# A change to a kernel

A Trainium2 kernel in raw Bass. Each change is traced through the code before it is run; then its result is given, and at the end why.

## The inputs

From the reference program:

~~~python
kernel_name = 'mk_pixart_seq_d4_seqx_r8_2205f4'
~~~

The reference program's inputs, by name, type and shape:

~~~text
x: float32 [32, 128, 128]
cond_1024: float32 [32, 128]
ctx_1024: float32 [32, 77, 128]
mask_BxS2_bf1: bool [32, 77]
mask_SxS_bk0: bool [128, 128]
L0_xcond_adaLN_W: float32 [128, 1152]
L0_xcond_adaLN_b: float32 [1152]
L0_xcond_norm1_w: float32 [128]
L0_xcond_qkv_W: float32 [128, 384]
L0_xcond_attn_out_W: float32 [128, 128]
L0_xcond_normc_w: float32 [128]
L0_xcond_cq_W: float32 [128, 128]
L0_xcond_ck_W: float32 [128, 128]
L0_xcond_cv_W: float32 [128, 128]
L0_xcond_co_W: float32 [128, 128]
L0_xcond_norm2_w: float32 [128]
L0_xcond_mlp_W1: float32 [128, 512]
L0_xcond_mlp_b1: float32 [512]
L0_xcond_mlp_W2: float32 [512, 128]
L0_xcond_mlp_b2: float32 [128]
L1_xcond_ln_gamma: float32 [128]
L1_xcond_ln_beta: float32 [128]
L1_xcond_Wq: float32 [128, 128]
L1_xcond_Wk: float32 [128, 128]
L1_xcond_Wv: float32 [128, 128]
L1_xcond_router_W: float32 [384, 3]
L1_xcond_router_b: float32 [3]
L1_xcond_e_w1: float32 [3, 384, 256]
L1_xcond_e_b1: float32 [3, 256]
L1_xcond_e_w2: float32 [3, 256, 128]
L1_xcond_e_b2: float32 [3, 128]
L1_xcond_gate_w1: float32 [384, 128]
L1_xcond_gate_b1: float32 [128]
L1_xcond_gate_w2: float32 [128, 128]
L1_xcond_gate_b2: float32 [128]
L1_xcond_out_w: float32 [128, 128]
L1_xcond_out_b: float32 [128]
L2_xcond_Wq: float32 [128, 128]
L2_xcond_bq: float32 [128]
L2_xcond_Wkv: float32 [128, 256]
L2_xcond_bkv: float32 [256]
L2_xcond_Wp: float32 [128, 128]
L2_xcond_bp: float32 [128]
L2_xcond_Wss_q: float32 [128, 256]
L2_xcond_bss_q: float32 [256]
L2_xcond_Wss_kv: float32 [128, 256]
L2_xcond_bss_kv: float32 [256]
L3_xcond_ln1_g: float32 [128]
L3_xcond_ln1_b: float32 [128]
L3_xcond_aff1_w: float32 [128, 256]
L3_xcond_aff1_b: float32 [256]
L3_xcond_ln2_g: float32 [128]
L3_xcond_ln2_b: float32 [128]
L3_xcond_aff2_w: float32 [128, 256]
L3_xcond_aff2_b: float32 [256]
L3_xcond_sa_qw: float32 [128, 128]
L3_xcond_sa_qb: float32 [128]
L3_xcond_sa_kw: float32 [128, 128]
L3_xcond_sa_kb: float32 [128]
L3_xcond_sa_vw: float32 [128, 128]
L3_xcond_sa_vb: float32 [128]
L3_xcond_sa_ow: float32 [128, 128]
L3_xcond_sa_ob: float32 [128]
L3_xcond_ca_qw: float32 [128, 128]
L3_xcond_ca_qb: float32 [128]
L3_xcond_ca_kw: float32 [128, 128]
L3_xcond_ca_kb: float32 [128]
L3_xcond_ca_vw: float32 [128, 128]
L3_xcond_ca_vb: float32 [128]
L3_xcond_ca_ow: float32 [128, 128]
L3_xcond_ca_ob: float32 [128]
L3_xcond_ffn_w1: float32 [128, 512]
L3_xcond_ffn_b1: float32 [512]
L3_xcond_ffn_w2: float32 [512, 128]
L3_xcond_ffn_b2: float32 [128]
~~~

## The kernel

This version passes the check below. Parts that the changes do not touch are left out, as marked.

~~~python
from contextlib import ExitStack
import numpy as np
import concourse.bass as bass
from concourse import mybir
F32 = mybir.dt.float32
F32R = mybir.dt.float32r
BF16 = mybir.dt.bfloat16
U8 = mybir.dt.uint8
U32 = mybir.dt.uint32
ALU = mybir.AluOpType
ACT = mybir.ActivationFunctionType
AX_X = mybir.AxisListType.X
B, S, D = 32, 128, 128
NH, HD = 16, 8
NG, NJ, TILE = 4, 4, 32
SK = 77
NE, RH, DFF = 3, 256, 512
# ... lines 18 to 21 left out
QUAD = 4
# ... lines 23 to 44 left out
NB = B // QUAD
# ... lines 46 to 54 left out
    def wait_ge(self, sem, value):
        if value > self.met.get(id(sem), 0):
            self.engine.wait_ge(sem, value)
            self.met[id(sem)] = value
# ... lines 59 to 68 left out
class Norm:
    def __init__(self, index, k, slot, kind, q):
        self.index, self.k, self.slot, self.kind, self.q, self.c = index, k, slot, kind, q, q % NB
# ... lines 72 to 92 left out
NORMS = norms()
NORM_OF = {(it.kind, it.q): it for it in NORMS}
NORM_AT = [{it.slot: it for it in NORMS if (it.q >= 2 * NB) == bool(phase)} for phase in range(2)]
BEFORE = {it.index: max([-1] + [o.index for o in NORMS if o.family == it.family and o.k == it.k - 1]) for it in NORMS}
BEFORE2 = {it.index: max([-1] + [o.index for o in NORMS if o.family == it.family and o.k == it.k - 2]) for it in NORMS}
A_NORMS = sum(it.q < 2 * NB for it in NORMS)
def slots_of(it):
    n, (lo, hi) = it.index - A_NORMS, (4 * q for q in PHASES[it.q >= 2 * NB])
    if 0 <= n < 4:
        return [lo - 16 + n // 2] * QUAD, lo - 16 + n // 2, (lo - 14, lo - 14, lo - 12, lo - 10)[n]
    if n in (4, 5):
        return [lo - 8] * QUAD, lo - 7, lo - 11 + n
    last = it.slot - (2 if it.family else 3)
    if last < lo + 3 or it.slot > hi:
        at = [last] * QUAD
    elif it.family:
        at = [last - 2 if it.kind == "l2k" else last - 1, last - 1, last, last]
    elif last < 4 * NB:
        at = [last - 1, last - 1, last, last]
    else:
        at = [last - 2, last, last, last]
    return at, it.slot - (1 if it.family else 2), it.slot - (2 if it.index == 1 else 1)
STATS_AT, ROOT_AT, XHAT_AT = ({} for _ in range(3))
for it_ in NORMS:
    stats_, root_, xhat_ = slots_of(it_)
    for slot_ in sorted(set(stats_)):
        seqs_ = [s_ for s_ in range(QUAD) if stats_[s_] == slot_]
        STATS_AT.setdefault((it_.q >= 2 * NB, slot_), []).append((it_, seqs_))
    ROOT_AT.setdefault((it_.q >= 2 * NB, root_), []).append(it_)
# ... lines 122 to 128 stand in the diff
PE_AT = {"live": 1, "ada0": 2, "ada1": 3, "kv": 4}
MODS = ["l2q", "l2k", "l3_1", "l3_2"]
FOLDS = ["l2", "l3s", "l3c"]
def gate_uses():
    uses = [(4 * (q + 2) + 2, q // NB, q % NB) for q in range(2 * NB)]
    uses += [(8 * NB + 2 * c + 3, 2, c) for c in range(NB)]
    return sorted(uses)
GATE_USES = gate_uses()
GATE_AT = {(g, c): k for k, (_, g, c) in enumerate(GATE_USES)}
def build(nc, a, out_x):
    with ExitStack() as ctx:
        def sb(name, shape, dt=F32):
            return ctx.enter_context(nc.sbuf_tensor(name, shape, dt))
        def psum(name, shape):
            return ctx.enter_context(nc.psum_tensor(name, shape, F32))
        def sem(name):
            return ctx.enter_context(nc.semaphore(name))
        gates_hbm = nc.dram_tensor("gates_hbm", (3, B, D), F32, kind="Internal").ap()
        x = sb("x", [S, B, D])
        ctxT = sb("ctxT", [D, B, SK])
        normT = sb("normT", [D, B, S])
        packs = {p: sb("pack_" + p, [128, PACK_COLS[p]]) for p in ("const", "cond", "w_l1")}
# ... lines 151 to 165 left out
        R = {name: rows_bc[:, k, :] for k, name in enumerate(ROWS)}
# ... lines 167 to 178 left out
        neg_kb = sb("neg_kb", [SK, B])
        live_diag = sb("live_diag", [B, B])
        live_bc = sb("live_bc", [128, B])
# ... lines 182 to 191 left out
        mv = [[sb(f"mv{f}{i}", [128, QUAD, 2]) for i in range(2)] for f in range(2)]
        logv = [sb(f"logv{f}", [128, QUAD]) for f in range(2)]
        rst = [[sb(f"rst{f}{i}", [128, QUAD]) for i in range(2)] for f in range(2)]
        xh = [sb(f"xh{f}", [128, QUAD, D]) for f in range(2)]
# ... lines 196 to 223 left out
        dve_setup, pe_setup, act_setup, pool_setup, pool_zeroed = (sem(s) for s in ("dve_setup", "pe_setup", "act_setup", "pool_setup", "pool_zeroed"))
        ln_bn, ln_stats, ln_log, ln_rstd = ([sem(f"{s}{f}") for f in range(2)] for s in ("ln_bn", "ln_stats", "ln_log", "ln_rstd"))
        ln_centred, ln_xhat, ln_turned, ln_scaled, ln_done = sem("ln_centred"), sem("ln_xhat"), sem("ln_turned"), sem("ln_scaled"), sem("ln_done")
# ... lines 227 to 255 left out
        def affine(it):
            seqs = slice(it.c * QUAD, (it.c + 1) * QUAD)
            if it.kind in ("l0", "l0c", "l0m"):
                i = ("l0", "l0c", "l0m").index(it.kind)
                ready, value = ((dve_setup, DVE_AT["l0A0"]), (dve_setup, DVE_AT["l0mod_live"]), (act_setup, ACT_AT["l0A2"]))[i]
# ... lines 261 to 268 left out
        def norm_source(it, s):
            if it.kind == "l2k":
                return ctx_of(NB + it.c)[:, s * D:(s + 1) * D]
            return x[:, it.c * QUAD + s, :]
# ... lines 273 to 303 left out
        def ctx_used(use):
            return (r_ev, use + 1) if use < NB else (ln_xhat, NORM_OF["l2k", 2 * NB + use - NB].index + 1)
        def gate_ready(g, c):
            return ld[f"g{GATE_AT[g, c] % 2}"], 16 * (GATE_AT[g, c] // 2 + 1)
        def gate_of(g, c):
            return g_bc[GATE_AT[g, c] % 2]
        def gate_used(k):
            _, g, c = GATE_USES[k]
            return (mlp_delta, c + 1) if g == 2 else (wo_read, g * NB + c + 1)
        def first_layer_at(t, hi):
            c, rest = divmod(t - 4 * hi, 2)
            return c if rest == 0 and 0 <= c < NB else None
        def folding_at(t, hi):
            return t - 4 * hi - 5 if 0 <= t - 4 * hi - 5 < FOLDING else None
        def second_layer_at(t, hi):
            c, rest = divmod(t - 4 * hi - 3, 2)
            return c if rest == 0 and 0 <= c < NB else None
        def k_bank(q):
            return quad_bank[:, :] if q else scores[:, 1, :]
        def rope_by_pool(q, which):
            return layer_of(q).rope and (q, which) != (0, 1)
        def mod_bank(c):
            return row_scores[:, 1, :] if c < 2 else scores[:, 0, :]
# ... lines 327 to 333 stand in the diff
            return ln_scaled, sum(not affine_by_act(o) for o in NORMS[:it.index + 1])
        def turned_in_quads(it):
            return not it.family or 0 < 4 * PHASES[it.q >= 2 * NB][1] - it.slot <= 5
        def turned_bank(it):
            return quad_bank[:, :] if turned_in_quads(it) else scores[:, 1, :]
        def out_bank(q):
            return scores[:, 1, :] if q + 2 in (2 * NB, 2 * NB + 1, NQ, NQ + 1) else quad_bank[:, :]
        def q_by_act(q):
            return NB <= q < 2 * NB or q >= 2 * NB + 1
        def first_quad(n):
            return any(4 * lo <= n < 4 * lo + 4 for lo, _ in PHASES)
        def from_end(n):
            return min(4 * hi - n for _, hi in PHASES if n < 4 * hi)
        def score_banks(n, h):
            return row_scores[:, :, :] if h and n % 2 and from_end(n) <= 5 else scores[:, 2 * h:2 * h + 2, :]
        def row_banks(n, h):
            return scores[:, 2:4, :] if h == 0 and first_quad(n) else row_scores[:, :, :]
        def row_banks_read(n, h):
            return max_done, 2 * n + h - (1 if first_quad(n) else 0)
        def k_ready(q):
            return (rope_done, 2 * q + 2) if layer_of(q).rope else (k_done, q - NB + 1)
        mask_f, mask_rc = p[0][:, 0:8, :], [p[0][:, NG * i:NG * (i + 1), :] for i in range(2)]
        lift_rc = [p[0][:, 8 + NG * i:8 + NG * (i + 1), :] for i in range(2)]
        live32, dead_bc = p[1][0:TILE, 6, :], p[1][:, 7, :]
        gates, gate_rows = p[1][0:B, 0:3, :], p[1][0:B, 3:6, :]
# ... lines 359 to 388 left out
        def tensor_program(e):
            w = Waits(e)
            def spread_live():
                w.wait_ge(ld["const"], 16)
                w.wait_ge(dve_setup, DVE_AT["live32"])
# ... lines 394 to 401 left out
            def gates_and_context():
                w.wait_ge(dve_setup, DVE_AT["live_diag"])
# ... lines 404 to 417 left out
            def turn_normed(it):
                w.wait_ge(ln_xhat, it.index + 1)
                for s in range(QUAD):
                    mm = e.transpose(turned_bank(it)[:, s * it.n:(s + 1) * it.n], xh[it.family][0:it.n, s, :],
# ... lines 422 to 428 left out
            def xn_ready(q):
# ... lines 430 to 432 left out
                else:
                    w.wait_ge(ln_done, NORM_OF[layer.name, q].index + 1)
# ... lines 435 to 442 left out
            def project_k(q, seqs=slice(0, QUAD)):
                layer = layer_of(q)
                at = slice(seqs.start * layer.nk, seqs.stop * layer.nk)
                if layer.name == "l2":
                    w.wait_ge(ln_done, NORM_OF["l2k", q].index + 1)
# ... lines 448 to 465 left out
            def mask_rows(n, h, opens):
                if layer_of(n // QUAD).mask == "qk":
                    w.wait_ge(dve_setup, DVE_AT["neg_qk"])
# ... lines 469 to 560 left out
            def first_layer(phase, c, hi, chunks=range(4)):
# ... lines 562 to 565 left out
                w.wait_ge(ln_done, NORM_OF[("l0m", "l3f")[phase], hi - NB + c].index + 1)
# ... lines 567 to 580 left out
            def attention(phase, first=-16, last=None):
                lo, hi = PHASES[phase]
                end = 4 * hi + TAIL if last is None else 4 * lo + last
                jobs, quads, norm_at = range(4 * lo, 4 * hi), range(lo, hi), NORM_AT[phase]
                def scores_read(t):
                    qi, cl = divmod(t, QUAD)
                    if t in norm_at and not turned_in_quads(norm_at[t]):
                        w.wait_ge(*turned_read(norm_at[t]))
# ... lines 589 to 592 left out
                def quads_read(t):
# ... lines 594 to 601 left out
                    if t in norm_at and turned_in_quads(norm_at[t]):
                        w.wait_ge(*turned_read(norm_at[t]))
# ... lines 604 to 647 left out
                for t in range(4 * lo + first, end):
# ... lines 649 to 661 left out
                        exact(t)
                        shift(t, 0)
                        if not is_wide(t):
                            shift(t, 1)
                    if is_wide(t):
                        quad_ahead(qi, cl)
                        shift(t, 1)
                    if t + 6 in jobs:
                        rows(t + 6, 0)
                    if masked:
                        mask_rows(t + 6, 0, False)
                        mask_scores(t, 1)
                        if cl == 3 and qi + 1 in quads:
                            w.wait_ge(nblk_done, qi + 2)
                    if masked or is_wide(t) and cl == 2:
                        quad_work(t, qi, cl)
                        if t - 1 in jobs:
                            weigh(t - 1)
                    else:
                        if t == 4 * hi:
                            first_layer(phase, 0, hi, range(2))
                        if t - 1 in jobs:
# ... lines 684 to 690 stand in the diff
                        quad_work(t, qi, cl)
                    if masked and cl == 2 and qi + 1 in quads:
                        turn_max(qi + 1)
                    if phase == 0 and last is None:
                        first_prototypes(t - 4 * hi)
                    if t == -11:
                        modulate(range(2, 9))
                    if t == -8:
                        gates_and_context()
                    if t == -7:
                        w.wait_ge(act_setup, ACT_AT["l0mod1"])
                        keep_busy(5, scores[:, 0, 0:128])
                    c = first_layer_at(t, hi)
                    if c is not None:
                        first_layer(phase, c, hi, range(0 if c else 2, 4))
                    if second_layer_at(t, hi) is not None:
                        second_layer(phase, second_layer_at(t, hi), hi)
                    if phase == 0 and folding_at(t, hi) is not None:
                        fold_weights(folding_at(t, hi))
            def first_prototypes(slot):
                if slot == 11:
                    w.wait_ge(exp_done, 16 * NB)
# ... lines 713 to 721 left out
                if slot == 15:
                    w.wait_ge(ln_done, A_NORMS)
# ... lines 724 to 766 left out
            def turn_nx(i):
                w.wait_ge(r_keys, i + 1)
                w.wait_ge(r_xhat, i + 1)
                for s in range(QUAD):
                    mm = e.transpose(bank_x[:, s * S:(s + 1) * S], xh[i % 2][:, s, :], ident)
# ... lines 772 to 813 left out
            def routed():
                w.wait_ge(mlp_act, 4 * NB)
                w.wait_ge(mlp_read, NB)
                for i in range(1, NB + 1):
# ... lines 818 to 843 left out
                        attention(1, -16, -12)
                    if last:
                        hidden_layer(c, 2)
                    if old:
                        expert_mix(m, 2)
                        expert_mix(m, 3)
                    if i == NB:
                        attention(1, -12, -10)
                    if last:
                        hidden_layer(c, 3)
                    if now:
                        turn_weights(i)
                    if last:
                        hidden_layer(c, 4)
                    if now:
                        evidence(i)
                    if last:
                        hidden_layer(c, 5)
                    if now:
                        evidence_logits(i)
                    if i == NB:
                        attention(1, -10, -8)
                    if last:
                        hidden_layer(c, 6)
                        if c == NB - 1:
                            w.wait_ge(ln_scaled, A_NORMS + 3)
                        gate_layer(c)
                    if i + 1 < NB:
                        project_keys(i + 1)
                attention(1, -8, -7)
                expert_mix(NB - 1, 0)
                w.wait_ge(h_z, HIDDEN * NB)
                w.wait_ge(g_z, NB)
                attention(1, -7, -5)
                expert_mix(NB - 1, 1)
                attention(1, -5, -4)
                expert_mix(NB - 1, 2)
                attention(1, -4, -3)
                expert_mix(NB - 1, 3)
                attention(1, -3, -2)
                w.wait_ge(m_done, QUAD * NB)
            def fold_weights(k):
                w.wait_ge(L("l1_qT"), 16)
                w.wait_ge(wo_read, 2 * NB - 2)
                w.wait_ge(ln_scaled, NORM_AT[0][8 * NB - 1].index + 1)
                w.wait_ge(fold_done, k)
                out = bank_x
                if k == 0:
                    w.wait_ge(fold_in, 1)
                    for c in range(6):
                        at = 2 * NE * RH + c * 128
                        e.matmul(out[:, c * B:(c + 1) * B], W["l1_w1"][:, at:at + 128], condT, start=True, stop=True)
                    e.matmul(out[:, 6 * B:7 * B], W["l1_gw1"][:, 2 * D:3 * D], condT, start=True, stop=True)
                    mm = e.matmul(out[:, 7 * B:(7 + NE) * B], W["ones"], router_in, start=True, stop=True)
                elif k == 1:
                    for c in range(4):
                        mm = e.matmul(out[:, c * D:(c + 1) * D], W["l1_w2T"][:, c * D:(c + 1) * D], W["l1_ow"],
                                      start=True, stop=True)
                elif k == 2:
                    for c in range(2):
                        e.matmul(out[:, c * D:(c + 1) * D], W["l1_w2T"][:, (4 + c) * D:(5 + c) * D], W["l1_ow"],
                                 start=True, stop=True)
                    mm = e.matmul(out[:, 2 * D:3 * D], W["l1_kT"], W["l1_qT"], start=True, stop=True)
                elif k == 3:
                    for c in range(NE):
                        mm = e.matmul(out[:, c * D:(c + 1) * D], b2_in[:, c, :], W["l1_ow"], start=True, stop=True)
                elif k == 4:
                    mm = e.matmul(out, W["l1_vT"], W["l1_w1"][:, NE * RH:NE * RH + 512], start=True, stop=True)
                else:
                    e.matmul(out[:, 0:256], W["l1_vT"], W["l1_w1"][:, NE * RH + 512:2 * NE * RH], start=True, stop=True)
# ... lines 914 to 919 left out
        def vector_program(e):
            w = Waits(e)
            def take_stats(it, seqs):
# ... lines 923 to 925 left out
                for s in seqs:
                    e.bn_stats(bn[f][0:it.n, s, :], norm_source(it, s)).then_inc(ln_bn[f], 1)
                w.wait_ge(ln_bn[f], QUAD * it.k + seqs[-1] + 1)
                w.wait_ge(ln_xhat, BEFORE2[it.index] + 1)
                for s in seqs:
                    e.bn_aggr(mv[f][it.k % 2][0:it.n, s, :], bn[f][0:it.n, s, :]).then_inc(ln_stats[f], 1)
            def setup_masks():
# ... lines 933 to 935 left out
                w.wait_ge(dve_setup, DVE_AT["mask_f"])
                e.tensor_reduce(live4[:, :], mask_rc[0], AX_X, ALU.max).then_inc(dve_setup, 1)
                w.wait_ge(dve_setup, DVE_AT["live4"])
                e.tensor_tensor(live32.rearrange("p (c s) -> p c s", c=NG), ident[0:TILE, 0:TILE].unsqueeze(1).to_broadcast([TILE, NG, TILE]),
                                live4[0:TILE, :].unsqueeze(2).to_broadcast([TILE, NG, TILE]), ALU.mult).then_inc(dve_setup, 1)
            def setup_rope():
                w.wait_ge(pe_setup, PE_AT["live"])
                for table, src in ((cos_live, W["rope_cos"]), (sin_live, W["rope_sin"])):
                    e.tensor_tensor(table[:, 0, :], av_bank[:, 0:S], src, ALU.mult).then_inc(dve_setup, 1)
                e.tensor_scalar(dead_bc, av_bank[:, 0:S], -1.0, 1.0, ALU.mult, ALU.add).then_inc(dve_setup, 1)
            def setup_modulation():
# ... lines 947 to 949 left out
                w.wait_ge(dve_setup, DVE_AT["l0mod0"])
                e.tensor_scalar(l0A[0][:, :], l0mod[:, 1, :], 1.0, W["l0_norm1"], ALU.add, ALU.mult).then_inc(dve_setup, 1)
            def setup_row_mask():
                e.tensor_scalar(dead4[:, :], live4[:, :], -1.0, 1.0, ALU.mult, ALU.add).then_inc(dve_setup, 1)
                w.wait_ge(dve_setup, DVE_AT["dead4"])
                e.tensor_tensor(lift_rc[0], mask_rc[0], dead4[:, :].unsqueeze(2).to_broadcast([128, NG, S]),
                                ALU.max).then_inc(dve_setup, 1)
                w.wait_ge(dve_setup, DVE_AT["lift_rows"])
                e.tensor_scalar(neg_qk[:, :, :], lift_rc[0], -1.0, -MASKED, ALU.add, ALU.mult).then_inc(dve_setup, 1)
            def setup_column_mask():
                w.wait_ge(dve_setup, DVE_AT["dead_bc"])
                e.tensor_tensor(lift_rc[1], mask_rc[1], dead_bc.unsqueeze(1).to_broadcast([128, NG, S]), ALU.max).then_inc(dve_setup, 1)
            def setup_context_mask():
                w.wait_ge(ld["mask_kv"], 16)
                e.tensor_copy(mk[:, :], mask_kv[:, :]).then_inc(dve_setup, 1)
                w.wait_ge(dve_setup, DVE_AT["mk"])
                e.tensor_reduce(live_b[:, :], mk[:, :], AX_X, ALU.max).then_inc(dve_setup, 1)
                w.wait_ge(dve_setup, DVE_AT["live_b"])
                e.tensor_scalar(dead_b[:, :], live_b[:, :], -1.0, 1.0, ALU.mult, ALU.add).then_inc(dve_setup, 1)
                w.wait_ge(dve_setup, DVE_AT["dead_b"])
                e.tensor_scalar(lift_b[:, :], mk[:, :], dead_b[:, 0:1], -1.0, ALU.max, ALU.add).then_inc(dve_setup, 1)
                w.wait_ge(dve_setup, DVE_AT["lift_b"])
                e.tensor_scalar(neg_bk[:, :], lift_b[:, :], -MASKED, None, ALU.mult).then_inc(dve_setup, 1)
                w.wait_ge(dve_setup, DVE_AT["neg_bk"])
                e.tensor_copy(neg_bk_bf[:, :], neg_bk[:, :]).then_inc(dve_setup, 1)
                e.tensor_scalar(live_diag[:, :], ident[0:B, 0:B], live_b[:, 0:1], None, ALU.mult).then_inc(dve_setup, 1)
            def setup_gates():
                w.wait_ge(pe_setup, PE_AT["kv"])
                w.wait_ge(ld["gate_rows"], 16)
                e.tensor_tensor(gates, av_bank[0:B, 0:3 * D].rearrange("p (g d) -> p g d", g=3), gate_rows,
# ... lines 980 to 989 stand in the diff
                w.wait_ge(ln_turned, it.index + 1)
                w.wait_ge(ln_done, it.index)
                e.tensor_tensor(by_seq(hat[:, 0:it.cols]), by_seq(turned_bank(it)[:, 0:it.cols]),
                                scale.unsqueeze(2).to_broadcast([128, QUAD, it.n]), ALU.mult).then_inc(ln_scaled, 1)
            def rotate(q, which):
                live = 0 if which == 0 else 1
                dst = (q_of, k_of)[which][q % 3]
                proj, freed = ((proj_q, (qblk_done, 4 * (q - 3) + 4)), (proj_k, (scores_done, 4 * (q - 3) + 4)))[which]
                bank = k_bank(q) if which else quad_bank[:, :]
                w.wait_ge(dve_setup, DVE_AT["sin0"])
                w.wait_ge(act_setup, ACT_AT["sin1"])
                w.wait_ge(proj, q + 1)
                w.wait_ge(*freed)
                e.tensor_tensor(by_seq(dst), by_seq(bank),
                                cos_live[:, live:live + 1, :].to_broadcast([128, QUAD, S]), ALU.mult).then_inc(rope_half, 1)
                w.wait_ge(rope_done, 2 * (q - 1) + which + 1)
                e.stream_shuffle(rot[which][:, :], bank, [i ^ (HD // 2) for i in range(TILE)]).then_inc(rope_half, 1)
                if not rope_by_pool(q, which):
                    w.wait_ge(rope_half, 4 * q + 2 * which + 2)
                    e.tensor_tensor(by_seq(rot[which][:, :]), by_seq(rot[which][:, :]),
                                    sin_live[:, live:live + 1, :].to_broadcast([128, QUAD, S]), ALU.mult).then_inc(rope_first, 1)
# ... lines 1011 to 1027 left out
            def split_max(q):
# ... lines 1029 to 1032 left out
                e.tensor_tensor(max_parts[:, :, 1, :], negmax[q % 2][:, :, :], max_parts[:, :, 0, :],
                                ALU.subtract).then_inc(max_split, 1)
            def spread_max(q):
                w.wait_ge(negmax_turned, q + 1)
                w.wait_ge(shifted, 8 * (q - 1))
                e.tensor_tensor(nblk[q % 2][:, :].rearrange("p (j s) -> p j s", j=NJ),
                                av_bank[:, max_cols].unsqueeze(1).to_broadcast([128, NJ, S]),
                                W["row_head"].unsqueeze(2).to_broadcast([128, NJ, S]), ALU.mult).then_inc(nblk_done, 1)
# ... lines 1041 to 1054 left out
            def residual(q):
                layer, c = layer_of(q), q % NB
                w.wait_ge(wo_done, q + 1)
                if layer.gated:
                    w.wait_ge(*gate_ready(q // NB, c))
                    w.wait_ge(x_gated, q - 1)
                    done = e.tensor_tensor(gated[q % 2][:, :], out_bank(q), gate_of(q // NB, c), ALU.mult)
                else:
                    w.wait_ge(x_biased, q - 2 * NB + 1)
                    done = e.tensor_tensor(quad(x, c), out_bank(q), quad(x, c), ALU.add)
                done.then_inc(wo_read, 1)
            def gated_perceptron(c, hi):
# ... lines 1067 to 1075 left out
                e.tensor_tensor(t, t, gate_of(2, c), ALU.mult).then_inc(mlp_delta, 1)
# ... lines 1077 to 1080 left out
            def routed_stats(i):
                w.wait_ge(mlp_added, i + 1)
                w.wait_ge(r_stats, i)
                for s in range(QUAD):
                    done = e.bn_stats(r_bns[:, s, :], x[:, i * QUAD + s, :])
                done.then_inc(r_bn, 1)
                w.wait_ge(r_bn, i + 1)
                w.wait_ge(r_xhat, i - 1)
                for s in range(QUAD):
                    done = e.bn_aggr(r_mv[i % 2][:, s, :], r_bns[:, s, :])
                done.then_inc(r_stats, 1)
            def prepare_folding():
# ... lines 1093 to 1095 left out
                for k in range(NE):
                    e.tensor_scalar(b2_in[:, k, :], W["ones"], W["l1_b2"][:, k:k + 1], None, ALU.mult)
                for i in range(2):
                    e.tensor_copy(keys[i][:, :, SK:KR], W["l1_router"][:, 0:NE].unsqueeze(1).to_broadcast([128, QUAD, NE]))
                e.tensor_tensor(router_in.rearrange("p (b r) -> p b r", b=B), condT.unsqueeze(2).to_broadcast([128, B, NE]),
                                W["l1_router"][:, 2 * NE:3 * NE].unsqueeze(1).to_broadcast([128, B, NE]),
                                ALU.mult).then_inc(fold_in, 1)
            def take_folded(k):
                out = bank_x
                w.wait_ge(fold_mm, k + 1)
                if k == 0:
# ... lines 1107 to 1110 left out
                    done = e.tensor_tensor(r_anchor[:, :, :], out[:, 7 * B:(7 + NE) * B].rearrange("p (b r) -> p b r", b=B),
                                           R["l1_router_b"][:, 0:NE].unsqueeze(1).to_broadcast([128, B, NE]), ALU.add)
                elif k == 1:
                    done = e.tensor_copy(W["l1_w2T"][:, 0:4 * D], out)
                elif k == 2:
                    e.tensor_copy(W["l1_w2T"][:, 4 * D:6 * D], out[:, 0:2 * D])
                    done = e.tensor_scalar(W["l1_qT"], out[:, 2 * D:3 * D], L1_SCALE, None, ALU.mult)
                elif k == 3:
                    done = e.tensor_tensor(b2_rows[:, :].rearrange("p (r d) -> p r d", r=NE),
                                           out[:, 0:NE * D].rearrange("p (r d) -> p r d", r=NE),
                                           R["l1_ob"].unsqueeze(1).to_broadcast([128, NE, D]), ALU.add)
                elif k == 4:
                    done = e.tensor_copy(W["l1_w1"][:, NE * RH:NE * RH + 512], out)
                else:
                    e.tensor_copy(W["l1_w1"][:, NE * RH + 512:2 * NE * RH], out[:, 0:256])
                    e.tensor_copy(W["l1_gw1"][:, D:2 * D], out[:, 256:384])
                    done = e.tensor_copy(W["l1_router"][:, NE:2 * NE], out[:, 384:384 + NE])
                done.then_inc(fold_done, 1)
            def softmax_max(i):
# ... lines 1130 to 1136 left out
                e.tensor_tensor(weights[i % 2], scores_i[:, :, 0:SK], r_m[:, :].unsqueeze(2).to_broadcast([128, QUAD, SK]),
                                ALU.subtract).then_inc(r_sub, 1)
            def softmax_divide(i):
# ... lines 1140 to 1144 left out
                e.tensor_tensor(weights[i % 2], weights[i % 2], r_rden[:, :].unsqueeze(2).to_broadcast([128, QUAD, SK]),
                                ALU.mult).then_inc(r_p, 1)
            def router_max(i):
# ... lines 1148 to 1156 left out
                e.tensor_tensor(r_le[:, :, :], r_lg[:, :, :], r_lm[:, :].unsqueeze(2).to_broadcast([128, QUAD, NE]),
                                ALU.subtract).then_inc(r_lsub, 1)
            def attention(phase, first=-16, last=None):
                lo, hi = PHASES[phase]
                end = 4 * hi + TAIL if last is None else 4 * lo + last
                jobs, quads, norm_at = range(4 * lo, 4 * hi), range(lo, hi), NORM_AT[phase]
# ... lines 1163 to 1178 left out
                for t in range(4 * lo + first, end):
# ... lines 1180 to 1202 left out
                    if wide:
                        stats(t)
                    if not masked and cl == 3 and qi + 1 in quads:
                        spread_max(qi + 1)
                    if t in norm_at and norm_at[t].family and not affine_by_act(norm_at[t]):
                        scale_normed(norm_at[t])
                    if wide:
                        own_residual(t)
                    if masked and cl == 2 and qi + 1 in quads:
                        w.wait_ge(negmax_turned, qi + 2)
                    if t - 1 in jobs:
                        turn_blocks(t - 1)
                    if masked and cl == 2 and qi + 1 in quads:
                        spread_max(qi + 1)
                    if not deferred(t):
                        own_affine(t)
                    if not wide:
                        stats(t)
                    if not wide and not deferred(t):
                        own_residual(t)
                    if cl == 3 and qi + 3 in quads and not layer_of(qi + 3).rope and not q_by_act(qi + 3):
# ... lines 1224 to 1238 stand in the diff
                            softmax_divide(0)
                        if t == 4 * hi + 17:
                            routed_stats(2)
                            router_max(0)
                    c = second_layer_at(t, hi)
                    if c is not None and phase == 0:
                        gated_perceptron(c, hi)
                    elif c is not None:
                        perceptron(c)
                    if phase == 0 and t == 4 * hi + 4:
                        prepare_folding()
                    if phase == 0 and folding_at(t, hi) is not None:
                        take_folded(folding_at(t, hi))
                    if phase == 0 and t == 4 * hi + 8:
                        routed_stats(0)
                        routed_stats(1)
            setup_masks()
            attention(0)
            def router_divide(i):
                w.wait_ge(r_lexp, i + 1)
                e.tensor_reduce(r_ls[:, :], r_le[:, :, :], AX_X, ALU.add).then_inc(r_lsum, 1)
                w.wait_ge(r_lsum, i + 1)
# ... lines 1261 to 1263 left out
                e.tensor_tensor(probs[i % 2][:, :, :], r_le[:, :, :], r_lr[:, :].unsqueeze(2).to_broadcast([128, QUAD, NE]),
                                ALU.mult).then_inc(r_probs, 1)
# ... lines 1266 to 1282 left out
            def mix(c, s):
# ... lines 1284 to 1294 left out
                e.tensor_scalar(steps[:, 0, :], t[:, 0:D], p_s[:, s, 0:1], None, ALU.mult).then_inc(m_step, 1)
                w.wait_ge(m_step, 2 * n + 1)
                e.scalar_tensor_tensor(steps[:, 1, :], t[:, D:2 * D], p_s[:, s, 1:2], steps[:, 0, :],
                                       ALU.mult, ALU.add).then_inc(m_step, 1)
                w.wait_ge(m_step, 2 * n + 2)
                w.wait_ge(d_added, c - 1)
                e.scalar_tensor_tensor(mixed[c % 2][:, s * D:(s + 1) * D], t[:, 2 * D:3 * D], p_s[:, s, 2:3], steps[:, 1, :],
                                       ALU.mult, ALU.add).then_inc(m_done, 1)
            def modulation(k):
# ... lines 1304 to 1310 left out
                else:
                    ln = f"l3_ln{k - 1}"
                    e.tensor_scalar(l2A[n][:, :], l2mod[n][:, 0, :], W[ln + "g"], None, ALU.mult)
                    e.scalar_tensor_tensor(l3B[n][:, :], l2mod[n][:, 0, :], W[ln + "b"], l2mod[n][:, 1, :],
                                           ALU.mult, ALU.add).then_inc(mod_done, 1)
            def output_biases():
                w.wait_ge(bias_mm, 1)
                for k, n in enumerate(FOLDS):
                    done = e.tensor_tensor(R[n + "_ob"], bank_x[:, k * D:(k + 1) * D], R[n + "_ob"], ALU.add)
                done.then_inc(bias_done, 1)
            for i in range(1, NB + 1):
# ... lines 1322 to 1362 left out
                if i == 3:
                    for k, n in enumerate(FOLDS):
                        w.wait_ge(L(n + "_vb"), 16)
                        e.tensor_scalar(vb_rows[k], W["ones"], W[n + "_vb"], None, ALU.mult).then_inc(bias_in, 1)
# ... lines 1367 to 1377 left out
        def scalar_program(e):
# ... lines 1379 to 1387 left out
            def setup_modulation():
                w.wait_ge(pe_setup, PE_AT["ada1"])
                for c in range(2, 9):
                    done = e.activation(l0mod[:, c, :], mod_bank(c)[:, c * B:(c + 1) * B], ACT.Identity, bias=W["l0_ada_b"][:, c:c + 1])
                done.then_inc(act_setup, 1)
# ... lines 1393 to 1395 left out
            def setup_column_mask():
                w.wait_ge(dve_setup, DVE_AT["lift_cols"])
                e.activation(neg_kq[:, :, :], lift_rc[1], ACT.Identity, bias=masked_col[:, 0:1], scale=-MASKED).then_inc(act_setup, 1)
            def root(it):
                f, i = it.family, it.k % 2
                w.wait_ge(ln_stats[f], QUAD * it.k + QUAD)
                w.wait_ge(ln_rstd[f], it.k)
                w.wait_ge(pool_setup, 1)
                e.activation(logv[f][0:it.n, :], mv[f][i][0:it.n, :, 1], ACT.Ln, bias=eps_col[0:it.n, 0:1]).then_inc(ln_log[f], 1)
                w.wait_ge(ln_log[f], it.k + 1)
                w.wait_ge(ln_xhat, BEFORE2[it.index] + 1)
                e.activation(rst[f][i][0:it.n, :], logv[f][0:it.n, :], ACT.Exp, scale=-0.5).then_inc(ln_rstd[f], 1)
# ... lines 1408 to 1419 left out
            def scale_and_shift(it):
                scale, shift, ready, value = affine(it)
                w.wait_ge(ready, value)
                w.wait_ge(ln_turned, it.index + 1)
                w.wait_ge(ln_done, it.index)
# ... lines 1425 to 1427 left out
                for s in range(QUAD):
                    at = slice(s * it.n, (s + 1) * it.n)
                    done = e.activation(norm_target(it)[:, at], turned_bank(it)[:, at], ACT.Identity, bias=shift[:, s:s + 1],
                                        scale=scale[:, s:s + 1])
                done.then_inc(ln_done, 1)
            def take_k(q):
# ... lines 1434 to 1438 left out
                if layer.mask == "kv":
                    done = e.copy(k_of[q % 3][:, 0:cols], quad_bank[:, 0:cols])
                else:
                    done = e.activation(k_of[q % 3][:, 0:cols], quad_bank[:, 0:cols], ACT.Identity,
                                        bias=W[layer.name + "_kb"])
                done.then_inc(k_done, 1)
            def take_q(q):
# ... lines 1446 to 1448 left out
                if layer_of(q).gated:
                    done = e.copy(q_of[q % 3], quad_bank[:, :])
                else:
                    done = e.activation(q_of[q % 3], quad_bank[:, :], ACT.Identity, bias=W[layer_of(q).name + "_qb"])
                done.then_inc(q_done, 1)
            def take_x(q):
                w.wait_ge(raw_turned, q % NB + 1)
                w.wait_ge(proj_q, q - 2)
                w.wait_ge(proj_k, q - 2)
                w.wait_ge(proj_v, q - 2)
                e.copy(xn[q % 3], quad_bank[:, :]).then_inc(raw_done, 1)
            def take_out(q):
                w.wait_ge(wo_done, q + 1)
                w.wait_ge(x_summed, q - 3 * NB - 1)
                e.copy(gated[q % 2][:, :], out_bank(q)).then_inc(wo_read, 1)
            def take_v(q):
                nk = layer_of(q).nk
                at = q % 2 * VCOLS + 16
                w.wait_ge(proj_v, q + 1)
                w.wait_ge(av_done, 4 * (q - 2) + 4)
                w.wait_ge(pool_setup, 2)
                e.copy(v[0:nk, at:at + VCOLS].rearrange("p (h c) -> p h c", c=TILE)[:, :, 0:HD],
                       scores[0:nk, 0, :].rearrange("p (h d) -> p h d", d=HD)).then_inc(v_done, 1)
            def exponentiate(n, h):
                layer, nk, b = layer_of(n // QUAD), layer_of(n // QUAD).nk, n % B
                hide = neg_kb[:, b:b + 1] if layer.mask == "kv" else 0.0
                w.wait_ge(shifted, 2 * n + h + 1)
                if n == 4 * PHASES[1][0]:
# ... lines 1477 to 1483 stand in the diff
            def first_prototypes(slot):
                if slot == 11:
                    take_keys(0)
                if slot == 12:
                    take_nx(0)
                if slot == 14:
                    e.preload_act_table_set("natural_log_exp_and_others")
                    w.wait_ge(r_sub, 1)
                    e.activation(weights[0], weights[0], ACT.Exp).then_inc(r_exp, 1)
                    routed_root(1)
                    take_weights(0)
                if slot == 15:
                    take_evidence(0)
                if slot == 17:
                    take_keys(1)
            def take_nx(i):
                w.wait_ge(r_turned, i + 1)
                w.wait_ge(h_mm, HIDDEN * (i - 1))
                e.activation(nx[i % 2], bank_x, ACT.Identity, bias=W["l1_beta"], scale=W["l1_gamma"]).then_inc(r_nx, 1)
            def take_keys(i):
                w.wait_ge(r_keys_mm, i + 1)
# ... lines 1505 to 1514 left out
            def attention(phase, first=-16, last=None):
                lo, hi = PHASES[phase]
                end = 4 * hi + TAIL if last is None else 4 * lo + last
                jobs, quads, norm_at = range(4 * lo, 4 * hi), range(lo, hi), NORM_AT[phase]
# ... lines 1519 to 1614 left out
        def pool_program(e):
# ... lines 1616 to 1628 left out
            def spread_q(n):
# ... lines 1630 to 1633 left out
                e.tensor_tensor(qblk[n % 2][:, :].rearrange("p (j s) -> p j s", j=NJ),
                                q_of[q % 3][:, s * S:(s + 1) * S].unsqueeze(1).to_broadcast([128, NJ, S]),
                                W["own_head"].unsqueeze(2).to_broadcast([128, NJ, S]), ALU.mult).then_inc(qblk_done, 1)
            def spread_k(n):
# ... lines 1638 to 1642 left out
                e.tensor_tensor(kblk_r[n % 2][:, 0:NJ * nk].rearrange("p (j k) -> p j k", j=NJ),
                                k_of[q % 3][:, s * nk:(s + 1) * nk].unsqueeze(1).to_broadcast([128, NJ, nk]),
                                W["own_head"].unsqueeze(2).to_broadcast([128, NJ, nk]), ALU.mult).then_inc(kblk_r_done, 1)
            def add_rotated(q, which):
                dst = (q_of, k_of)[which][q % 3]
                w.wait_ge(rope_half, 4 * q + 2 * which + 2)
                e.tensor_tensor(by_seq(rot[which][:, :]), by_seq(rot[which][:, :]),
                                sin_live[:, which:which + 1, :].to_broadcast([128, QUAD, S]), ALU.mult).then_inc(rope_turned, 1)
                w.wait_ge(rope_turned, 2 * q + which + 1 - (q > 0))
                e.tensor_tensor(dst, dst, rot[which][:, :], ALU.add).then_inc(rope_done, 1)
            def normalise_x(it):
                f, i = it.family, it.k % 2
                w.wait_ge(ln_rstd[f], it.k + 1)
                w.wait_ge(ln_turned, BEFORE[it.index] + 1)
                hat_x = xh[f][0:it.n, :, :]
                e.tensor_tensor(hat_x, norm_sources(it), mv[f][i][0:it.n, :, 0:1].to_broadcast([it.n, QUAD, D]),
                                ALU.subtract).then_inc(ln_centred, 1)
                w.wait_ge(ln_centred, it.index + 1)
                e.tensor_tensor(hat_x, hat_x, rst[f][i][0:it.n, :].unsqueeze(2).to_broadcast([it.n, QUAD, D]),
                                ALU.mult).then_inc(ln_xhat, 1)
            def shift_normed(it):
                _, shift, ready, value = affine(it)
                w.wait_ge(ready, value)
                w.wait_ge(*turned_read(it))
# ... lines 1667 to 1672 left out
            def normalise(n):
                w.wait_ge(rden_done, n + 1)
                w.wait_ge(attnT_done, n - 1)
                e.tensor_tensor(attn[n % 2][:, :].rearrange("p (k d) -> p k d", d=HD),
                                nat[n % 2][:, :, :].rearrange("p i (k c) -> p (i k) c", c=16)[:, :, 0:HD],
                                rden[n % 2][:, :].unsqueeze(2).to_broadcast([128, NH, HD]), ALU.mult).then_inc(attn_done, 1)
            def add_rows(c, row, done):
                xs = x[:, c * QUAD:(c + 1) * QUAD, :]
                e.tensor_tensor(xs, xs, R[row].unsqueeze(1).to_broadcast([128, QUAD, D]), ALU.add).then_inc(done, 1)
            def add_gated(q):
                w.wait_ge(wo_read, q + 1)
                w.wait_ge(ln_xhat, NORM_OF[layer_of(q).name, q].index + 1)
                xs = quad(x, q % NB)
                e.tensor_tensor(xs, xs, gated[q % 2][:, :], ALU.add).then_inc(x_gated, 1)
            def add_out(q):
                w.wait_ge(wo_read, q + 1)
                w.wait_ge(x_biased, q - 2 * NB + 1)
                xs = quad(x, q % NB)
                e.tensor_tensor(xs, xs, gated[q % 2][:, :], ALU.add).then_inc(x_summed, 1)
            def attention(phase, first=-16, last=None):
                lo, hi = PHASES[phase]
                end = 4 * hi + TAIL if last is None else 4 * lo + last
                jobs, quads, norm_at = range(4 * lo, 4 * hi), range(lo, hi), NORM_AT[phase]
                for t in range(4 * lo + first, end):
                    qi, cl = divmod(t, QUAD)
                    if t + 1 in jobs:
                        spread_q(t + 1)
                    if cl == 0 and qi + 2 in quads and rope_by_pool(qi + 2, 0):
                        add_rotated(qi + 2, 0)
                    if cl == 1 and qi + 2 in quads and rope_by_pool(qi + 2, 1):
                        add_rotated(qi + 2, 1)
                    if t + 7 in jobs:
                        spread_k(t + 7)
                    if t - 2 in jobs:
                        normalise(t - 2)
# ... lines 1708 to 1714 stand in the diff
                    if cl == 1 and qi in quads and not layer_of(qi).gated:
                        layer = layer_of(qi)
                        w.wait_ge(bias_done, 1)
                        if layer.name == "l3c":
                            w.wait_ge(raw_turned, qi % NB + 1)
                        else:
                            w.wait_ge(ln_xhat, NORM_OF[layer.name, qi].index + 1)
                        add_rows(qi % NB, layer.name + "_ob", x_biased)
                    if cl == 3 and qi - 2 in quads and layer_of(qi - 2).gated:
                        add_gated(qi - 2)
                    if cl == 3 and qi - 2 in quads and sum_by_pool(qi - 2):
                        add_out(qi - 2)
                    if phase == 0 and t in (4 * hi + 11, 4 * hi + 15):
                        routed_x((t - 4 * hi - 11) // 4)
                    if phase == 0 and second_layer_at(t, hi) is not None:
                        add_perceptron(second_layer_at(t, hi))
            def routed_x(i):
                hat_x, xs = xh[i % 2][:, :, :], x[:, i * QUAD:(i + 1) * QUAD, :]
                w.wait_ge(r_rstd, i + 1)
                w.wait_ge(r_turned, i - 1)
                w.wait_ge(ln_turned, A_NORMS)
                e.tensor_tensor(hat_x, xs, r_mv[i % 2][:, :, 0:1].to_broadcast([128, QUAD, D]), ALU.subtract).then_inc(r_centred, 1)
                w.wait_ge(r_centred, i + 1)
                e.tensor_tensor(hat_x, hat_x, r_rst[i % 2][:, :].unsqueeze(2).to_broadcast([128, QUAD, D]),
                                ALU.mult).then_inc(r_xhat, 1)
# ... lines 1740 to 1744 left out
            for i in range(NB + 2):
# ... lines 1746 to 1752 left out
                if m >= 0:
# ... lines 1754 to 1756 left out
                    e.tensor_tensor(mixed[m % 2][:, :], mixed[m % 2][:, :], gate_sig[m % 2], ALU.mult).then_inc(d_mul, 1)
# ... lines 1758 to 1766 left out
        def sync_program(e):
# ... lines 1768 to 1780 left out
            w.wait_ge(dve_setup, DVE_AT["neg_bk_bf"])
            for g in range(NG):
                e.dma_start(neg_row[TILE * g:TILE * g + 1, :, :], neg_bk_bf[:, :]).then_inc(ld["neg_row"], 16)
            w.wait_ge(dve_setup, DVE_AT["gates"])
            e.dma_start(gates_hbm.rearrange("g b d -> b g d"), gates).then_inc(gates_stored, 16)
# ... lines 1786 to 1914 left out
~~~

## The check

Each version is built for the chip and then run in the instruction-level simulator with its race detector on. The run must end, and the outputs must be finite and agree with the reference within bounds. A version can fail by a data race, a semaphore race, a deadlock, NaN or inf, wrong values, a read of memory that it has not written, or a refusal by the build. The simulator fills memory that was never written with NaN and refuses most reads of bytes that still belong to an earlier tile.

## Change 1, to the kernel above

~~~diff
--- before.py
+++ after.py
@@ -122,7 +122,7 @@
     XHAT_AT.setdefault((it_.q >= 2 * NB, xhat_), []).append(it_)
 DVE_SETUP = ["mask_f", "live4", "live32", "cos0", "sin0", "dead_bc", "l0mod0", "l0A0",
              "mk", "live_b", "dead_b", "lift_b", "neg_bk", "neg_bk_bf", "live_diag", "dead4", "lift_rows", "neg_qk",
-             "gates", "neg_kb", "live_bc", "l0A1_live", "l0mod_live", "lift_cols"]
+             "gates", "neg_kb", "live_bc", "lift_cols", "l0A1_live", "l0mod_live"]
 ACT_SETUP = ["cos1", "sin1", "ident_bf", "select", "ones_bf", "l0mod1", "l0A1", "l0A2", "neg_kq"]
 ACT_AT = {name: k + 1 for k, name in enumerate(ACT_SETUP)}
 DVE_AT = {name: k + 1 for k, name in enumerate(DVE_SETUP)}
@@ -327,7 +327,7 @@
         def q_ready(q):
             return (rope_done, 2 * q + 1) if layer_of(q).rope else (q_done, q - NB + 1)
         def affine_by_act(it):
-            return A_NORMS + 3 <= it.index < A_NORMS + 7
+            return it.index < 3 or A_NORMS + 3 <= it.index < A_NORMS + 7
         def turned_read(it):
             if affine_by_act(it):
                 return ln_done, it.index + 1
@@ -684,7 +684,7 @@
                             weigh(t - 1)
                         if t + 6 in jobs:
                             mask_rows(t + 6, 0, False)
-                        if t in (-6, -4, -3):
+                        if t == -6:
                             keep_busy(3, scores[:, 0, 0:128])
                         if cl == 3 and qi + 1 in quads:
                             turn_max(qi + 1)
@@ -980,10 +980,20 @@
                                 ALU.add).then_inc(dve_setup, 1)
                 e.tensor_copy(neg_kb[:, :], av_bank[0:SK, 3 * D:3 * D + B]).then_inc(dve_setup, 1)
                 e.tensor_copy(live_bc[:, :], av_bank[:, 3 * D + B:3 * D + 2 * B]).then_inc(dve_setup, 1)
+            def setup_live():
                 w.wait_ge(dve_setup, DVE_AT["live_bc"])
                 w.wait_ge(act_setup, ACT_AT["l0A2"])
                 for t in (l0A[1][:, :], l0mod[:, 3, :]):
                     e.tensor_tensor(t, t, live_bc[:, :], ALU.mult).then_inc(dve_setup, 1)
+            def normalise_first():
+                it = NORMS[0]
+                w.wait_ge(ln_rstd[0], 1)
+                for s in range(QUAD):
+                    done = e.tensor_scalar(xh[0][:, s, :], norm_source(it, s), mv[0][0][:, s, 0:1], rst[0][0][:, s:s + 1],
+                                           ALU.subtract, ALU.mult)
+                    if s == QUAD - 2:
+                        done.then_inc(ln_centred, 1)
+                done.then_inc(ln_xhat, 1)
             def scale_normed(it):
                 scale, _, ready, value = affine(it)
                 w.wait_ge(ready, value)
@@ -1224,15 +1234,18 @@
                         take_q(qi + 3)
                     if t == -13:
                         setup_rope()
+                        normalise_first()
                     if t == -12:
                         setup_modulation()
                         setup_context_mask()
                     if t == -10:
                         setup_row_mask()
-                    if t == -7:
+                    if t == -6:
                         setup_gates()
                     if t == -4:
                         setup_column_mask()
+                    if t == 1:
+                        setup_live()
                     if phase == 0 and last is None:
                         if t == 4 * hi + 13:
                             softmax_max(0)
@@ -1477,7 +1490,7 @@
                     w.wait_ge(d_added, NB)
                 w.wait_ge(av_done, n - 1)
                 w.wait_ge(gates_stored, 16)
-                w.wait_ge(dve_setup, len(DVE_SETUP))
+                w.wait_ge(dve_setup, DVE_AT["lift_cols"])
                 e.activation(p[n % 2][0:nk, 8 * h:8 * h + 8, :],
                              score_banks(n, h)[0:nk].rearrange("p g (j q) -> p (g j) q", j=NJ), ACT.Exp,
                              bias=hide, scale=HEAD_SCALE).then_inc(exp_done, 1)
@@ -1708,7 +1721,8 @@
                     if t - 1 in norm_at and not affine_by_act(norm_at[t - 1]):
                         shift_normed(norm_at[t - 1])
                     for it in XHAT_AT.get((phase == 1, t), ()):
-                        normalise_x(it)
+                        if it.index:
+                            normalise_x(it)
                         if it.kind == "l3f":
                             w.wait_ge(ln_xhat, it.index + 1)
                             add_rows(it.c, "l3_b2", ffn_biased)
~~~

### Trace

**Step 1, the hunks.**
1. `DVE_SETUP`: "lift_cols" moves from place 24 to 22; "l0A1_live" and "l0mod_live" become 23 and 24.
2. `affine_by_act` gains `it.index < 3`. This touches `ln_scaled`, `ln_done`, and the engine that reads the turned bank for norms 0 to 2.
3. The PE's `keep_busy(3, scores[:, 0, 0:128])` stays only at t = -6.
4. `setup_gates` is split, and `setup_live` takes the `l0A[1]` and `l0mod[:, 3, :]` products. `normalise_first` is new on DVE: it writes `xh[0]` and increments `ln_centred` and `ln_xhat`.
5. DVE calls: `normalise_first` at -13, `setup_gates` from -7 to -6, `setup_live` at 1.
6. `exponentiate` waits for "lift_cols" instead of all of `DVE_SETUP`.
7. Pool skips `normalise_x` for index 0.

**Step 2, does the list match the issue order of increments?** `setup_masks` gives 1 to 3 and `setup_rope` 4 to 6. At t = -12, `setup_modulation` gives 7 and 8 and `setup_context_mask` gives 9 to 15. `setup_row_mask` at -10 gives 16 to 18. At -6, `setup_gates` gives 19 (gates), 20 (neg_kb) and 21 (live_bc). `setup_column_mask` at -4 gives 22, and `setup_live` at t = 1 gives 23 and 24. Every name has its own number. The printed waits go through `DVE_AT`, so they move with the list.

**Step 3, is the shorter wait in `exponentiate` enough for `p`?** The setup data inside `p` are mask_rc, lift_rc, live32, dead_bc, gates and gate_rows. The last DVE accesses to them are `setup_gates` (19) and `lift_cols` (22). The DMA read of gates is held by `w.wait_ge(gates_stored, 16)`. `setup_live` touches only `l0A[1]`, `l0mod` and `live_bc`, none of which lies in `p`. The value 22 covers what is needed. The l0c affine still asks for `DVE_AT["l0mod_live"]`, now 24, and comes with q >= 8, far after t = 1.

**Step 4, is `normalise_first` ordered?** It waits `ln_rstd[0] >= 1`, which ACT's `root` raises after `ln_stats[0] >= 4`, so mv and rst are written. The scalars are `[128, 1]` fp32 SBUF operands, which are legal. Only instructions 2 and 3 carry increments. The Trainium skill describes VectorE as strict FIFO, and PE reads `xh[0]` only after `ln_xhat >= 1`, which instruction 3 raises.

Could Pool's increment for index 1 come first? If norm 1 is of family 0, `normalise_x` waits `ln_turned >= BEFORE + 1 = 1`, and PE's turn of norm 0 needs `ln_xhat >= 1`, so the increments are ordered. The family property is left out, so that part is conditional. The slots of norm 0 are left out too.

**Step 5, who serves norms 0 to 2 now?** ACT's `scale_and_shift` waits l0A0, `ln_turned` and `ln_done >= it.index`, then adds one to `ln_done`. The ACT call site and DVE's `own_affine` are left out, but `scale_normed` is the only printed increment of `ln_scaled`, and these three norms no longer belong to it. `turned_read` counts with `sum(not affine_by_act(o) ...)`, so norm 3 gives 1 instead of 4 and adapts by itself. The `ln_done` totals are unchanged.

**Step 6, does any wait on `ln_scaled` use a literal count?** Two do, both on PE: `w.wait_ge(ln_scaled, NORM_AT[0][8 * NB - 1].index + 1)` in `fold_weights`, and `w.wait_ge(ln_scaled, A_NORMS + 3)` in `routed`. Neither is changed by the diff.

**Step 7, `fold_weights`.** Let i be the index at slot 63. `ln_scaled` used to reach i + 1 when norm i was scaled, and now stands at i - 2 there. The wait thus needs norms up to i + 3. `fold_weights(0)` is issued at t = 64 + 5 = 69. First layers run at 64, 66, 68, which suggests norms two slots apart, so i + 3 would sit near slot 69. The slot list is left out, so whether it is turned before this wait stays open. It is a possible stall.

**Step 8, `routed`.** With NB = 8, A_NORMS counts l0, l0c and l0m, which is 24, so the wait asks for 27.
- Before the change: all 24 norms of phase 0 and indices 24, 25, 26 are scaled by DVE, giving exactly 27. Indices 27 to 30 are ACT's.
- After it: phase 0 gives 21 and indices 24 to 26 bring 24. Indices 27 to 30 add nothing. The value 27 needs indices 31, 32 and 33 to be scaled.

**Step 9, can norms 31 to 33 be scaled before PE passes the wait?** `scale_normed` waits `ln_turned >= it.index + 1`, so PE must have turned norm 33. Before the wait, PE has run only `attention(1, -16, -12)`, `(1, -12, -10)` and `(1, -10, -8)`, with last relative slot -9. By `slots_of`, n = 0 has its xhat at lo - 14, and n = 4 and 5 have theirs at lo - 7 and lo - 6. `norm_at` holds one norm per slot, so even eight slots starting at -16 could not hold n = 0 to 9. Norm 33 is n = 9. Its turn lies in `attention(1, -8, -7)` or later, behind the blocked wait in PE's program order.

**Step 10, can something else raise `ln_scaled`?** ACT raises `ln_done` and Pool's printed code does not raise `ln_scaled`. PE therefore waits for 27 while DVE can only reach 24, and DVE waits for PE's turns. `met` does not drop the wait either, since any earlier satisfied value is smaller. The cycle does not depend on timing.

**Step 11, remaining places.** Moving `setup_gates` to -6 lengthens the life of `av_bank`. The next printed PE writer there is `turn_max`, at t = -1 for quad 0, and its wait is left out. The dropped `keep_busy` calls take no printed wait with them.

**Step 12, weighing.** The setup renumbering, the `p` reuse and `normalise_first` hold as far as printed. The fixed count `A_NORMS + 3` in `routed` disagrees by three with the new `affine_by_act`, and it blocks PE on every schedule. The count in `fold_weights` may stall even earlier, with the same kind of failure. The forecast is a deadlock.

Verdict before the run: it deadlocks (chance of passing: 4 in 100).

### Result

The version deadlocked.

~~~text
DeadlockException: Deadlock detected!
simulate(): machine quiescent with 8 timeline(s) still parked — deadlock:
  Core 0: PE waits for DVE, DVE waits for PE.
  Core 0: PE is stuck at I-3989 (EventSemaphore, just before kernel.py:895): ln_scaled (Sem146) is 19 and must be >= 21. DVE I-10426 (TensorTensor, kernel.py:1002) would add 1, but comes 7 instructions after I-10416, where DVE is stuck; 29 more instructions would add to it.
  Core 0: DVE is stuck at I-10416 (TensorTensor, kernel.py:1117): fold_mm (Sem191) is 0 and must be >= 1. PE I-3997 (Matmult, kernel.py:897) would add 1, but comes 8 instructions after I-3989, where PE is stuck; 5 more instructions would add to it.
  Core 0: ACT is stuck at I-13628 (EventSemaphore, just before kernel.py:1575): mlp_in (Sem184) is 12 and must be >= 13. PE I-4005 (Matmult, kernel.py:569) would add 1, but comes 14 instructions after I-3989, where PE is stuck; 19 more instructions would add to it.
  Core 0: PL is stuck at I-15878 (EventSemaphore, just before kernel.py:1699): wo_read (Sem179) is 15 and must be >= 16. ACT I-14525 (TensorCopy, kernel.py:1476) would add 1, but comes 543 instructions after I-13628, where ACT is stuck; 24 more instructions would add to it.
  Core 0: SP is stuck at I-17117 (DMACopy, kernel.py:1808): wo_read (Sem179) is 15 and must be >= 16. ACT I-14525 (TensorCopy, kernel.py:1476) would add 1, but comes 543 instructions after I-13628, where ACT is stuck; 24 more instructions would add to it.
~~~

## Trying a fix

Step 7 found this: PE's wait before line 895 in `fold_weights` sees `ln_scaled` at 19 and wants 21, though norm 20 now needs 18. Step 8 names the same slip in `routed`. Both need the count that `turned_read` computes.

~~~diff
--- before.py
+++ after.py
@@ -867,5 +867,5 @@
                         hidden_layer(c, 6)
                         if c == NB - 1:
-                            w.wait_ge(ln_scaled, A_NORMS + 3)
+                            w.wait_ge(*turned_read(NORMS[A_NORMS + 2]))
                         gate_layer(c)
                     if i + 1 < NB:
@@ -886,5 +886,5 @@
                 w.wait_ge(L("l1_qT"), 16)
                 w.wait_ge(wo_read, 2 * NB - 2)
-                w.wait_ge(ln_scaled, NORM_AT[0][8 * NB - 1].index + 1)
+                w.wait_ge(*turned_read(NORM_AT[0][8 * NB - 1]))
                 w.wait_ge(fold_done, k)
                 out = bank_x
~~~

`turned_read` gives 18 for norm 20 and 24 for norm 26, so each wait again names the norm it protected before and neither needs a later turn. 19 already satisfies the first. The remaining risks are a literal count of `ln_scaled` in a left-out line, or a race later in the run that the deadlock hid. The printed orderings leave both unlikely. Chance of passing: 88 in 100.

The patched version passed the check.

The run confirms that the two waits closed the deadlock and that no fault hidden behind them fails the check; the patched version was not run on a chip. The patch cures the fault: each wait again names the norm it named before, with no added order and no part of the change given up. The hunks were run together, so neither is proven alone. The printed lines show no further literal count of `ln_scaled`.

## Why change 1 failed

A wait on a running count must ask for at least the number of increments issued up to and including the one it protects. It may ask for more only if the extra increments do not themselves need the waiter to go on. That follows from the code and the message. In the passing kernel DVE scaled every phase 0 norm, so index + 1 was that number, and `A_NORMS + 3` was it for the first three norms of phase 1. With norms 0 to 2 moved to ACT, the count 21 in `fold_weights` needs DVE to scale norm 23. DVE reaches that only after `take_folded(0)`, which waits for `fold_mm`, and PE raises `fold_mm` only after this wait.

A chip would hang too, because the waits are unsatisfiable in program order. The Trainium skill's page on debugging hangs names that as a cause (not run).

The trace in hindsight. The forecast was right. Steps 6 and 7 found the wait that the message names. Step 7 rested on left-out slots and left the stall open; the result settles it: norm 22 was still unscaled when PE and DVE stopped. Its guess of norms two slots apart did not hold: that would put norm 22 at slot 67, yet DVE had not scaled it when it stopped in `take_folded(0)` at slot 69. Step 7 asked only about the turn on PE and missed that DVE's own wait for `fold_mm` stands before the scaling. Steps 8 to 10 made the `routed` wait the certain fault. Its arithmetic holds (24 reachable, 27 asked), but no run reached that wait unmended, and the patched version replaces it together with the other. The family and slot doubts of step 4 rest on left-out lines; the patched version passed with `normalise_first` unchanged.

To carry over. When a change moves some items' work to another engine, recompute every wait that derives a semaphore count from an item's index or a constant, not only those that go through the helper. Then check whether the later increments needed come before or behind the waiter.
